# Reordering the closing slot and tail of the fused attention and FFN kernel, with the last row's down-projection, residual add and store done in two column halves

A Trainium2 kernel in raw Bass, reviewed for correctness before it was run.

## The reference

~~~python
import numpy as np
import jax
import jax.numpy as jnp
def _softmax(x, axis=-1):
    return jax.nn.softmax(x, axis=axis)
def _gelu(x):
    return jax.nn.gelu(x, approximate=True)
def _silu(x):
    return jax.nn.silu(x)
def _sigmoid(x):
    return jax.nn.sigmoid(x)
def _layernorm(x, axis=-1, eps=1e-05):
    m = jnp.mean(x, axis=axis, keepdims=True)
    v = jnp.var(x, axis=axis, keepdims=True)
    return (x - m) / jnp.sqrt(v + eps)
def _scatter_add(tgt, idx, src, axis=0):
    return tgt.at[idx].add(src)
def _segment_sum(src, seg, n):
    return jax.ops.segment_sum(src, seg, n)
kernel_name = 'mk_flamingo_gated_d1_seqx_r4_356c52'
def setup_inputs(seed: int=0):
    np.random.seed(seed)
    _w = jnp.asarray
    def _rec_inputs():
        import jax
        import jax.numpy as jnp
        _rk = jax.random.key(seed)
        x = -0.000125 + 0.9999 * jax.random.normal(jax.random.fold_in(_rk, 1), (32, 128, 512), jnp.float32)
        _lenS = 128 - jax.random.randint(jax.random.fold_in(_rk, 7), (32,), 0, max(1, 128 // 4) + 1, jnp.int32)
        _lenS2 = 128 - jax.random.randint(jax.random.fold_in(_rk, 8), (32,), 0, max(1, 128 // 4) + 1, jnp.int32)
        _ctx_2048P = jax.random.normal(jax.random.fold_in(_rk, 11), (32, 16, 512), jnp.float32)
        _ctx_2048c = jax.random.dirichlet(jax.random.fold_in(_rk, 511), 0.3 * jnp.ones((16,), jnp.float32), (32, 128))
        _ctx_2048t = jnp.einsum('bsk,bkd->bsd', _ctx_2048c, _ctx_2048P)
        _ctx_2048t = _ctx_2048t * jax.lax.rsqrt(jnp.mean(jnp.square(_ctx_2048t)) + 1e-12) * 0.953939
        ctx_2048 = 1.72703e-05 + 1.00003 * (_ctx_2048t + 0.3 * jax.random.normal(jax.random.fold_in(_rk, 611), (32, 128, 512), jnp.float32))
        _g = jax.random.normal(jax.random.fold_in(_rk, 9001), (2, 1), jnp.float32)
        _g = jnp.sign(_g) * jnp.maximum(jnp.abs(_g), 1.0) + (_g == 0) * 1.0
        g_xattn = _g[0]
        g_ffn = _g[1]
        return (x, ctx_2048, g_xattn, g_ffn)
    x, ctx_2048, g_xattn, g_ffn = _rec_inputs()
    def _L0_xattn_setup():
        import jax, jax.numpy as jnp
        import numpy as np
        DIM = 512
        NH = 16
        HD = DIM // NH
        EPS = 1e-06
        IMG_LEN = 257
        def rms_norm(x, w, eps=EPS):
            xf = x.astype(jnp.float32)
            y = xf * jax.lax.rsqrt(jnp.mean(xf * xf, axis=-1, keepdims=True) + eps)
            return y.astype(x.dtype) * w
        def linear(x, w, b):
            return jnp.einsum('blc,oc->blo', x, w) + b
        def attention(q, k, v):
            scale = 1.0 / jnp.sqrt(jnp.asarray(HD, q.dtype))
            scores = jnp.einsum('bqhd,bkhd->bhqk', q, k) * scale
            probs = jax.nn.softmax(scores, axis=-1)
            return jnp.einsum('bhqk,bkhd->bqhd', probs, v)
        key = jax.random.key(seed)
        ks = jax.random.split(key, 12)
        B, L = (2, 2048)
        s = 0.02
        inp = {'x': jax.random.normal(ks[0], (B, L, DIM), jnp.float32), 'context': jax.random.normal(ks[1], (B, 769, DIM), jnp.float32), 'q_w': jax.random.normal(ks[2], (DIM, DIM), jnp.float32) * s, 'q_b': jnp.zeros((DIM,), jnp.float32), 'k_w': jax.random.normal(ks[3], (DIM, DIM), jnp.float32) * s, 'k_b': jnp.zeros((DIM,), jnp.float32), 'v_w': jax.random.normal(ks[4], (DIM, DIM), jnp.float32) * s, 'v_b': jnp.zeros((DIM,), jnp.float32), 'k_img_w': jax.random.normal(ks[5], (DIM, DIM), jnp.float32) * s, 'k_img_b': jnp.zeros((DIM,), jnp.float32), 'v_img_w': jax.random.normal(ks[6], (DIM, DIM), jnp.float32) * s, 'v_img_b': jnp.zeros((DIM,), jnp.float32), 'o_w': jax.random.normal(ks[7], (DIM, DIM), jnp.float32) * s, 'o_b': jnp.zeros((DIM,), jnp.float32), 'norm_q_w': jnp.ones((DIM,), jnp.float32), 'norm_k_w': jnp.ones((DIM,), jnp.float32), 'norm_k_img_w': jnp.ones((DIM,), jnp.float32)}
        return inp
    _L0_xattn_all = _L0_xattn_setup()
    _L0_xattn_in = {k: v for k, v in _L0_xattn_all.items() if k in ('q_w', 'q_b', 'k_w', 'k_b', 'v_w', 'v_b', 'k_img_w', 'k_img_b', 'v_img_w', 'v_img_b', 'o_w', 'o_b', 'norm_q_w', 'norm_k_w', 'norm_k_img_w')}
    del _L0_xattn_all
    def _L0_ffn_setup():
        import jax, jax.numpy as jnp
        import numpy as np
        DIM = 512
        HIDDEN = 2048
        GROUP = 64
        def _ternary_weight(w, group_size):
            wb = w.astype(jnp.bfloat16)
            wg = wb.reshape(-1, group_size)
            scale = jnp.clip(jnp.mean(jnp.abs(wg), axis=-1, keepdims=True), 1e-08, None)
            q = jnp.clip(jnp.round(wg / scale), -1.0, 1.0)
            qs = (q * scale).reshape(w.shape).astype(w.dtype)
            return w + jax.lax.stop_gradient(qs - w)
        def _rms_norm(x):
            eps = jnp.asarray(jnp.finfo(x.dtype).eps, x.dtype)
            ms = jnp.mean(jnp.square(x), axis=-1, keepdims=True)
            return x * jax.lax.rsqrt(ms + eps)
        key = jax.random.key(seed)
        k_x, k_fc, k_proj = jax.random.split(key, 3)
        x = jax.random.normal(k_x, (4, 1024, DIM), dtype=jnp.float32)
        W_fc = jax.random.normal(k_fc, (HIDDEN, DIM), dtype=jnp.float32) / np.sqrt(DIM)
        W_proj = jax.random.normal(k_proj, (DIM, HIDDEN), dtype=jnp.float32) / np.sqrt(HIDDEN)
        return {'x': x, 'W_fc': W_fc, 'W_proj': W_proj}
    _L0_ffn_all = _L0_ffn_setup()
    _L0_ffn_in = {k: v for k, v in _L0_ffn_all.items() if k in ('W_fc', 'W_proj')}
    del _L0_ffn_all
    return {'x': x, 'ctx_2048': ctx_2048, 'g_xattn': g_xattn, 'g_ffn': g_ffn, 'L0_xattn_q_w': _L0_xattn_in['q_w'], 'L0_xattn_q_b': _L0_xattn_in['q_b'], 'L0_xattn_k_w': _L0_xattn_in['k_w'], 'L0_xattn_k_b': _L0_xattn_in['k_b'], 'L0_xattn_v_w': _L0_xattn_in['v_w'], 'L0_xattn_v_b': _L0_xattn_in['v_b'], 'L0_xattn_k_img_w': _L0_xattn_in['k_img_w'], 'L0_xattn_k_img_b': _L0_xattn_in['k_img_b'], 'L0_xattn_v_img_w': _L0_xattn_in['v_img_w'], 'L0_xattn_v_img_b': _L0_xattn_in['v_img_b'], 'L0_xattn_o_w': _L0_xattn_in['o_w'], 'L0_xattn_o_b': _L0_xattn_in['o_b'], 'L0_xattn_norm_q_w': _L0_xattn_in['norm_q_w'], 'L0_xattn_norm_k_w': _L0_xattn_in['norm_k_w'], 'L0_xattn_norm_k_img_w': _L0_xattn_in['norm_k_img_w'], 'L0_ffn_W_fc': _L0_ffn_in['W_fc'], 'L0_ffn_W_proj': _L0_ffn_in['W_proj']}
def reference(x, ctx_2048, g_xattn, g_ffn, L0_xattn_q_w, L0_xattn_q_b, L0_xattn_k_w, L0_xattn_k_b, L0_xattn_v_w, L0_xattn_v_b, L0_xattn_k_img_w, L0_xattn_k_img_b, L0_xattn_v_img_w, L0_xattn_v_img_b, L0_xattn_o_w, L0_xattn_o_b, L0_xattn_norm_q_w, L0_xattn_norm_k_w, L0_xattn_norm_k_img_w, L0_ffn_W_fc, L0_ffn_W_proj):
    import jax
    import jax.numpy as jnp
    def _L0_xattn_ref(x, context, q_w, q_b, k_w, k_b, v_w, v_b, k_img_w, k_img_b, v_img_w, v_img_b, o_w, o_b, norm_q_w, norm_k_w, norm_k_img_w):
        import jax, jax.numpy as jnp
        import numpy as np
        DIM = 512
        NH = 16
        HD = DIM // NH
        EPS = 1e-06
        IMG_LEN = 257
        def rms_norm(x, w, eps=EPS):
            xf = x.astype(jnp.float32)
            y = xf * jax.lax.rsqrt(jnp.mean(xf * xf, axis=-1, keepdims=True) + eps)
            return y.astype(x.dtype) * w
        def linear(x, w, b):
            return jnp.einsum('blc,oc->blo', x, w) + b
        def attention(q, k, v):
            scale = 1.0 / jnp.sqrt(jnp.asarray(HD, q.dtype))
            scores = jnp.einsum('bqhd,bkhd->bhqk', q, k) * scale
            probs = jax.nn.softmax(scores, axis=-1)
            return jnp.einsum('bhqk,bkhd->bqhd', probs, v)
        B, L, _ = x.shape
        ctx_img = context[:, :IMG_LEN]
        ctx_txt = context[:, IMG_LEN:]
        q = rms_norm(linear(x, q_w, q_b), norm_q_w).reshape(B, L, NH, HD)
        k = rms_norm(linear(ctx_txt, k_w, k_b), norm_k_w).reshape(B, -1, NH, HD)
        v = linear(ctx_txt, v_w, v_b).reshape(B, -1, NH, HD)
        k_img = rms_norm(linear(ctx_img, k_img_w, k_img_b), norm_k_img_w).reshape(B, -1, NH, HD)
        v_img = linear(ctx_img, v_img_w, v_img_b).reshape(B, -1, NH, HD)
        img_x = attention(q, k_img, v_img)
        txt_x = attention(q, k, v)
        out = (txt_x + img_x).reshape(B, L, DIM)
        return linear(out, o_w, o_b)
    def _L0_ffn_ref(x, W_fc, W_proj):
        import jax, jax.numpy as jnp
        import numpy as np
        DIM = 512
        HIDDEN = 2048
        GROUP = 64
        def _ternary_weight(w, group_size):
            wb = w.astype(jnp.bfloat16)
            wg = wb.reshape(-1, group_size)
            scale = jnp.clip(jnp.mean(jnp.abs(wg), axis=-1, keepdims=True), 1e-08, None)
            q = jnp.clip(jnp.round(wg / scale), -1.0, 1.0)
            qs = (q * scale).reshape(w.shape).astype(w.dtype)
            return w + jax.lax.stop_gradient(qs - w)
        def _rms_norm(x):
            eps = jnp.asarray(jnp.finfo(x.dtype).eps, x.dtype)
            ms = jnp.mean(jnp.square(x), axis=-1, keepdims=True)
            return x * jax.lax.rsqrt(ms + eps)
        w1 = _ternary_weight(W_fc, GROUP)
        h = jnp.einsum('bsd,hd->bsh', x, w1)
        h = jnp.square(jax.nn.relu(h))
        hn = _rms_norm(h)
        w2 = _ternary_weight(W_proj, GROUP)
        return jnp.einsum('bsh,dh->bsd', hn, w2)
    x = x + jnp.tanh(g_xattn[0]) * _L0_xattn_ref(_layernorm(x, axis=-1), ctx_2048, L0_xattn_q_w, L0_xattn_q_b, L0_xattn_k_w, L0_xattn_k_b, L0_xattn_v_w, L0_xattn_v_b, L0_xattn_k_img_w, L0_xattn_k_img_b, L0_xattn_v_img_w, L0_xattn_v_img_b, L0_xattn_o_w, L0_xattn_o_b, L0_xattn_norm_q_w, L0_xattn_norm_k_w, L0_xattn_norm_k_img_w)
    x = x + jnp.tanh(g_ffn[0]) * _L0_ffn_ref(_layernorm(x, axis=-1), L0_ffn_W_fc, L0_ffn_W_proj)
    return x
_drawn_inputs = setup_inputs
def setup_inputs(seed=0):
    import zlib
    import numpy as np
    out = dict(_drawn_inputs(seed))
    spreads = {'L0_xattn_q_b': (0.0, 0.1),
     'L0_xattn_k_b': (0.0, 0.1),
     'L0_xattn_v_b': (0.0, 0.1),
     'L0_xattn_k_img_b': (0.0, 0.1),
     'L0_xattn_v_img_b': (0.0, 0.1),
     'L0_xattn_o_b': (0.0, 0.1),
     'L0_xattn_norm_q_w': (1.0, 0.2),
     'L0_xattn_norm_k_w': (1.0, 0.2),
     'L0_xattn_norm_k_img_w': (1.0, 0.2)}
    factors = {}
    for name, (base, spread) in spreads.items():
        noise = np.random.default_rng([zlib.crc32(name.encode()), seed]).standard_normal(out[name].shape)
        drawn = base * np.exp(spread * noise) if base else spread * noise
        out[name] = jnp.asarray(drawn.astype(out[name].dtype))
    for name, factor in factors.items():
        out[name] = (out[name] * factor).astype(out[name].dtype)
    return out
~~~

## The kernel before

This version passed the check below.

Parts that the change does not touch are left out, as marked.

~~~python
from contextlib import ExitStack
import concourse.bass as bass
from concourse import mybir
F32 = mybir.dt.float32
F16 = mybir.dt.float16
BF16 = mybir.dt.bfloat16
ALU = mybir.AluOpType
ACT = mybir.ActivationFunctionType
AX = mybir.AxisListType
P = 128
LN_EPS = 1e-5
QK_EPS = 1e-6
FFN_EPS = 2.0 ** -23
TINY = 1e-30
GROUP = 64
TERNARY_CLIP = 1.001171767711639404296875e-08
X_SCALE = 2.0 ** 10
W_MAX = 2.0 ** 10
W_SUM = 2.0 ** 15
C_MAX = 2.0 ** 14
QK_SCALE = 2.0 ** 10
V_SCALE = 2.0 ** -18
LOG_P_SCALE = 9.70406052783923
R_MAX = 181.0
def gated_cross_attention_kernel(nc, x, ctx_t, gains, wq_t, wk_t, wv_t, wo_t, q_b, k_b, o_b, norm_q, norm_k, v_b,
                                 w_fc_t, w_proj_t, out):
    NT = x.shape[0]
    D = x.shape[2]
    C = D // P
    HID = w_fc_t.shape[2]
    M = HID // P
    HD = 32
    H = D // HD
    J = 4
    NG = NT // J
    R = 2 * P
    UP = 4
    LAG = 4
    NU = HID * D // (P * 512)
    HALVES = 11
    TD = 3
    TABS = 4
    TAHEAD = 3
    PR = 3
    assert C == 4 and M == 4 * UP and H == 16 and NT % J == 0
    stack = ExitStack()
    with stack:
        def sb(name, shape, dt=F32):
            return stack.enter_context(nc.sbuf_tensor(name, shape, dt))
        def sem(name):
            return stack.enter_context(nc.semaphore(name))
        def sems(name, n):
            return [sem(f"{name}{i}") for i in range(n)]
        score_pair = stack.enter_context(nc.psum_tensor("score_pair", [P, 1024], F32))
        score_ps = [score_pair[:, 0:512], score_pair[:, 512:1024]]
        score_ps += [stack.enter_context(nc.psum_tensor(f"score_ps{i}", [P, 512], F32)) for i in (2, 3)]
        k_ps, q_ps, v_ps = score_ps[0:3]
        up_pair = stack.enter_context(nc.psum_tensor("up_pair", [P, 1024], F32))
        up_ps, up_b = up_pair[:, 0:512], up_pair[:, 512:1024]
        mix_pair = stack.enter_context(nc.psum_tensor("mix_pair", [P, 1024], F32))
# ... lines 61 to 229 left out
        ones_b_ready, hpart_ready = sem("ones_b_ready"), sems("hpart_ready", 4)
        down_done, out_ready = (sem(n) for n in ("down_done", "out_ready"))
        block = stack.enter_context(nc.Block())
        def need(eng, s, n):
# ... lines 234 to 241 left out
        def ternary_place(p):
            if p < NU // 2:
                return w1[:, p // 2, p % 2 * 1024:(p % 2 + 1) * 1024]
            return w2[:, 2 * p - NU:2 * p - NU + 2, :].rearrange("p m d -> p (m d)")
        def ternary_stage(b):
            return (b, 2) if b < 4 else (2 + b % 2, 3 + (b - 4) // 2)
        @block.sync
        def _(sp):
# ... lines 250 to 287 left out
                need(sp, s_done, t)
                sp.dma_start_transpose(chunks(kt), flat(k_rows)).then_inc(kt_in, 16)
            def transpose_x1(t):
                sp.wait_ge(flo_ready, t + 1)
                need(sp, up_done, 2 * UP * (t // 2 - 1))
                sp.dma_start_transpose(ft[t // 2 % 2][:, :, t % 2 * P:(t % 2 + 1) * P], flat(x1_rows)).then_inc(ft_in, 16)
            def transpose_p(t, b):
                n = 4 * t + b
                sp.wait_ge(plo_ready, n + 1)
                if b == 0:
                    need(sp, alo_ready, t)
                else:
                    need(sp, pv_done, n - 3)
                sp.dma_start_transpose(chunks(pt[b]), flat(p_rows[n % PR])).then_inc(pt_in[b], 16)
            def transpose_at(t):
                sp.wait_ge(alo_ready, t + 1)
                need(sp, o_done, t)
                sp.dma_start_transpose(chunks(at), flat(at_rows)).then_inc(at_in, 16)
            def store(t, i):
                sp.wait_ge(out_ready, t + 1)
                sp.dma_start(out[bass.ds(t, 1), :, :], out_sb[i % 2][:, :]).then_inc(out_free[i % 2], 16)
            def last_transposes():
                t = NT - 1
                for b in range(4):
                    transpose_p(t, b)
                transpose_x1(t - 1)
                store(NT - LAG - 2, (NT - 2) % LAG)
                transpose_at(t)
                store(NT - LAG - 1, (NT - 1) % LAG)
                transpose_x1(t)
            def slot(t):
                s = t - 1
                if t < NT:
                    transpose_p(t, 0)
                    transpose_p(t, 1)
                    transpose_p(t, 2)
                if t + 3 < NT:
                    load_context(t + 3, (t + 3) % 2)
                if t < NT:
                    transpose_p(t, 3)
                if t + 1 < NT:
                    transpose_k(t + 1)
                    transpose_q(t + 1)
# ... lines 331 to 416 left out
            transpose_q(5)
            transpose_at(4)
            transpose_k(5)
            load_x(7, 3)
            transpose_x1(3)
            transpose_x(6)
            transpose_p(5, 0)
            transpose_p(5, 1)
            transpose_p(5, 2)
            transpose_p(5, 3)
            transpose_k(6)
            transpose_q(6)
            transpose_at(5)
            load_x(8, 0)
            transpose_x1(4)
            store(0, 0)
            load_context(8, 0)
            transpose_x(7)
            for t in range(6, NT - 1):
                slot(t)
            last_transposes()
            for i in range(LAG):
                store(NT - LAG + i, i)
            for i in range(2):
                sp.wait_ge(out_free[i], 16 * (NT // 2 + 1))
        @block.tensor
        def _(pe):
            def first_rows():
                pe.wait_ge(consts_ready, 5)
                pe.wait_ge(xn_ready, 1)
                for c in range(C):
                    last = nc.tensor.transpose(tr_a[:, c * P:(c + 1) * P], xn[:, c * P:(c + 1) * P], ident[:, :])
                last.then_inc(xt_done, 1)
            def project(dst, hi, lo, w, done):
                for c in range(C):
                    col = slice(c * P, (c + 1) * P)
                    nc.tensor.matmul(dst[:, :], hi[:, col], w_hi[w][:, c, :], start=(c == 0), stop=False)
                    nc.tensor.matmul(dst[:, :], hi[:, col], w_lo[w][:, c, :], start=False, stop=False)
                    last = nc.tensor.matmul(dst[:, :], lo[:, col], w_hi[w][:, c, :], start=False, stop=(c == C - 1))
                last.then_inc(done, 1)
            def project_first(dst, rows, w, done):
                pe.wait_ge(stage_in[w], 16)
                for c in range(C):
                    last = nc.tensor.matmul(dst[:, :], rows[:, c * P:(c + 1) * P], stage[w][:, c * D:(c + 1) * D],
                                            start=(c == 0), stop=(c == C - 1))
                last.then_inc(done, 1)
            def first_query():
                pe.wait_ge(xt_first_ready, 1)
                project_first(q_ps, xt_first, 0, q_done)
            def first_key():
                pe.wait_ge(ctx_in[0], 16)
                project_first(k_ps, ctx_sb[0], 1, k_done)
            def first_value():
                pe.wait_ge(ctx_in[0], 16)
                project_first(v_ps, ctx_sb[0], 2, v_done)
            def spread(dst, column, done, eye=ident):
                nc.tensor.matmul(dst[:, 0:P], column.to_broadcast([P, P]), eye[:, :], start=True, stop=True).then_inc(done, 1)
            def ffn_up(g, j, f, dst, banks=2):
                t, i, n = J * g + j, (j // 2 + 1) % 2, UP * (j % 2) + f
                if n == 0:
                    pe.wait_ge(ft_in, 16 * t)
                need(pe, relu_ready, piece(t, f) - banks + 1)
                if piece(t, f) == 0:
                    pe.wait_ge(tern_ready, NU // 2)
                    pe.wait_ge(raw_ready, HALVES)
                if t == J and f == 0:
                    pe.wait_ge(tscale_ready, 2 * NU)
                if f == 1 and j % 2 == 0 and g < NG:
                    need(pe, hms_ready, pairs_before(g, j))
                for u in range(2):
                    m = 2 * n + u
                    half = slice(u * R, (u + 1) * R)
                    for c in range(C):
                        w = w1[:, c, m * P:(m + 1) * P]
                        nc.tensor.matmul(dst[:, half], w, ft[i][:, c, :], start=(c == 0), stop=False)
                        last = nc.tensor.matmul(dst[:, half], w, ft[i][:, C + c, :], start=False, stop=(c == C - 1))
                last.then_inc(up_done, 1)
            def ffn_down(t, blocks, dst):
                i = t // 2 % 2
                if 0 in blocks and dst is mix_ps:
                    pe.wait_ge(attn_ready, min(2 * NT, 2 * (t + LAG) + 2))
                for m in blocks:
                    if t % 2 == 0 and m % 2 == 0:
                        pe.wait_ge(hlo_ready, UP * (t - t % 2) + m // 2 + 1)
                    if t == 0:
                        pe.wait_ge(tern_ready, (NU + m) // 2 + 1)
                    row = slice(m * R + t % 2 * P, m * R + t % 2 * P + P)
                    nc.tensor.matmul(dst[:, :], ht_hi[i][:, row], w2[:, m, :], start=(m == 0), stop=False)
                    last = nc.tensor.matmul(dst[:, :], ht_lo[i][:, row], w2[:, m, :], start=False, stop=(m == M - 1))
                    if m == M - 1:
                        last.then_inc(down_done, 1)
            def square_sums(t):
                pe.wait_ge(hsum_ready, 2 * UP * (t // 2 + 1))
                pe.wait_ge(relu_ready, UP * (t + 2))
                for i in range(2):
                    nc.tensor.matmul(up_ps[:, i:i + 1], hh_sum[:, i * P:(i + 1) * P], ones_col[:, :], start=True,
                                     stop=True).then_inc(hss_done, 1)
            def square_sums_split(t):
                if t == 2:
                    pe.wait_ge(ones_b_ready, 1)
                pe.wait_ge(hpart_ready[3], t // 2)
                pe.wait_ge(relu_ready, UP * (t + 2))
                for i in range(2):
                    for n in range(3):
                        last = nc.tensor.matmul(up_ps[:, i:i + 1], hh_parts[:, n, i * P:(i + 1) * P], ones_b[:, 0:1],
                                                start=(n == 0), stop=(n == 2))
                    last.then_inc(hss_done, 1)
            def group_sum(n, dst):
                nc.tensor.matmul(dst, group_mean[:, :], abs_w[n // 2 % TABS][:, n % 2 * 512:(n % 2 + 1) * 512], start=True,
                                 stop=True).then_inc(gsum_done, 1)
            def ternary_pair(p, t=0):
# ... lines 528 to 533 left out
                if p < NU // 2:
                    need(pe, attn_ready, 2 * t - 1)
                    for k in range(8):
                        last = nc.tensor.matmul(fc_ps[:, 16 * p + 2 * k:16 * p + 2 * k + 2], abs_w[p % TABS][:, k * P:(k + 1) * P],
                                                group_mean[:, 0:P:GROUP], start=True, stop=True)
                    last.then_inc(fc_cols, 1)
            def ternary_half(n):
                pe.wait_ge(abs_ready, n // 2 + 1)
                pe.wait_ge(tscale_ready, n)
                group_sum(n, up_b)
            def scores(t):
# ... lines 545 to 551 left out
                for u in range(4):
                    col = slice(u * P, (u + 1) * P)
                    for n, (q, k) in enumerate(((qt_hi, kt_hi), (qt_hi, kt_lo), (qt_lo, kt_hi))):
                        for b in range(4):
                            row = slice(b * HD, (b + 1) * HD)
                            last = nc.tensor.matmul(score_ps[b][:, col], q[row, col], k[row, col], start=(n == 0),
                                                    stop=(n == 2))
                last.then_inc(s_done, 1)
            def values(t):
                need(pe, x1_ready, t)
                need(pe, out_ready, t - LAG)
                if t == 0:
                    pe.wait_ge(attn_set, 2)
# ... lines 565 to 567 left out
                for b in range(4):
                    pe.wait_ge(pt_in[b], 16 * t + 16)
                    for u in range(4):
                        h = 4 * u + b
                        q = slice(u * P, (u + 1) * P)
                        dst = pv_ps[b // 2][:, b % 2, u, :]
                        nc.tensor.matmul(dst, pt[b][:, 0, q], v_hi[:, h, :], start=True, stop=False)
                        nc.tensor.matmul(dst, pt[b][:, 0, q], v_lo[:, h, :], start=False, stop=False)
                        last = nc.tensor.matmul(dst, pt[b][:, 1, q], v_hi[:, h, :], start=False, stop=True)
                    last.then_inc(pv_done, 1)
            def wide_values(t):
                need(pe, x1_ready, t)
                need(pe, out_ready, t - LAG)
                for b in range(4):
                    pe.wait_ge(pt_in[b], 16 * t + 16)
# ... lines 583 to 586 left out
                    for u in range(4):
# ... lines 588 to 591 left out
                        last = nc.tensor.matmul(dst[:, 0:HD + 1], pt[b][:, 1, q], v_hi[:, h, :], start=False, stop=True)
                    last.then_inc(pv_done, 1)
            def project_out(t):
                if t == 0:
                    pe.wait_ge(w_lo_ready[3], 1)
# ... lines 597 to 606 left out
            def spread_fc_top():
                pe.wait_ge(fc_top_part, 1)
                spread(mix_ps, fc_top[:, :], fc_top_spread)
            def spread_weight(s, dst):
                pe.wait_ge(w_top_part[s], 1)
# ... lines 612 to 616 left out
            def constant_row():
# ... lines 618 to 620 left out
                for c in range(C):
                    last = nc.tensor.matmul(tr_a[:, :], vb_wide[:, c, :], stage[3][:, c * D:(c + 1) * D], start=(c == 0),
                                            stop=(c == C - 1))
                last.then_inc(wov_done, 1)
            def next_keys(t):
                pe.wait_ge(plo_ready, 4 * t + 1)
                pe.wait_ge(clo_ready, t + 1)
                if t == 0:
                    pe.wait_ge(w_lo_ready[1], 1)
                project(k_ps, ct_hi, ct_lo, 1, k_done)
            def next_queries(t):
                pe.wait_ge(plo_ready, 4 * t + 2)
# ... lines 633 to 641 left out
            def next_context(t):
                pe.wait_ge(attn_ready, 2 * t + 2)
                pe.wait_ge(ctx_part_ready, t + 3)
                spread(tr_a, ctx_part[:, :], ctx_spread, ident_b)
            def warm(n, t=0):
                pe.wait_ge(w_hi_ready, 1)
                need(pe, attn_ready, 2 * t - 1)
                for _ in range(n):
                    nc.tensor.matmul(mix_ps[:, 0:384], group_mean[:, :], warm_rows, start=True, stop=True)
            def slot(t):
                s = t - 1
                g, j = s // J, s % J
                more = not last_slot(t)
                scores(t)
                ffn_down(s - LAG, range(4, 12), mix_ps)
                project_out(s)
                ffn_up(g, j, 0, up_b)
                ffn_down(s - LAG, range(12, 15), mix_ps)
                if more:
                    next_keys(t)
                ffn_down(s - LAG, range(15, 16), mix_ps)
                if s % 2 == 0:
                    square_sums_split(s - LAG)
                if more:
                    next_queries(t)
                    ffn_up(g, j, 1, up_ps)
                    next_values(t)
                wide_values(t)
                ffn_up(g, j, 2, up_b)
                if more:
                    ffn_up(g, j, 3, up_ps)
                if t + 2 < NT:
                    next_context(t)
                ffn_down(s + 1 - LAG, range(0, 4 if more else 16), mix_ps)
            def closing_slot():
                t, s, g = NT - 1, NT - 2, NG - 1
                scores(t)
                ffn_down(s - LAG, range(4, 12), mix_ps)
                project_out(s)
                ffn_down(s - LAG, range(12, 15), mix_ps)
                ffn_up(g, 2, 0, up_b)
                square_sums(s - LAG)
                ffn_down(s - LAG, range(15, 16), mix_ps)
                pe.wait_ge(plo_ready, 4 * t + 1)
                ffn_down(t - LAG, range(0, 12), k_ps)
                ffn_up(g, 2, 1, up_ps)
                ffn_down(t - LAG, range(12, 16), k_ps)
                ffn_up(g, 2, 2, up_b)
                values(t)
                ffn_up(g, 2, 3, up_ps)
                ffn_up(g, 3, 0, up_b)
                ffn_up(g, 3, 1, up_ps)
                project_out(t)
                pe.wait_ge(out_ready, NT - LAG)
                ffn_down(NT - LAG, range(0, 4), k_ps)
                ffn_up(g, 3, 2, up_b)
                ffn_down(NT - LAG, range(4, 8), k_ps)
                ffn_up(g, 3, 3, up_ps)
            def last_piece(n):
                ffn_up(NG, n // UP, n % UP, score_ps[1 + n % 3], 3)
            spread_context(0, up_b)
            first_rows()
            spread_weight(0, up_b)
            spread_weight(1, up_b)
            first_query()
            first_key()
            spread_weight(2, up_b)
            spread_weight(3, up_ps)
            spread_context(1, up_ps[:, P:2 * P])
            first_value()
            scores(0)
            constant_row()
            ternary_pair(0)
            next_keys(0)
            next_queries(0)
            next_values(0)
            values(0)
            warm(5, 1)
            next_context(0)
            ternary_pair(1, 1)
# ... lines 722 to 726 left out
            ternary_pair(4, 1)
            project_out(0)
            next_keys(1)
            next_queries(1)
            values(1)
            ternary_pair(5, 2)
            next_context(1)
# ... lines 734 to 736 left out
            scores(2)
            project_out(1)
            next_keys(2)
            next_queries(2)
            spread_fc_top()
            next_values(2)
            ternary_pair(8)
            values(2)
            next_context(2)
            ternary_pair(9)
# ... lines 747 to 750 left out
            ffn_up(0, 2, 0, up_ps, 1)
            project_out(2)
            ternary_half(22)
            ffn_up(0, 2, 1, up_ps, 1)
# ... lines 755 to 760 left out
            ternary_half(24)
            values(3)
            next_values(3)
            next_context(3)
# ... lines 765 to 771 left out
            warm(4, 4)
            project_out(3)
            ternary_half(27)
            next_keys(4)
# ... lines 776 to 778 left out
            next_values(4)
            values(4)
            ternary_half(29)
            ffn_up(0, 3, 2, up_ps, 1)
            ffn_down(0, range(0, 4), mix_ps)
            next_context(4)
            ternary_half(30)
            ffn_up(0, 3, 3, up_ps, 1)
            ternary_half(31)
            ffn_down(0, range(4, 12), mix_ps)
            scores(5)
            project_out(4)
            ffn_up(1, 0, 0, up_b)
            square_sums(0)
            ffn_up(1, 0, 1, up_ps)
            next_keys(5)
            next_queries(5)
            ffn_down(0, range(12, 15), mix_ps)
            ffn_down(0, range(15, 16), mix_ps)
            ffn_up(1, 0, 2, up_b)
            next_values(5)
            values(5)
            ffn_up(1, 0, 3, up_ps)
            next_context(5)
            ffn_down(1, range(0, 4), mix_ps)
            for t in range(6, NT - 1):
                slot(t)
            closing_slot()
            last_piece(0)
            ffn_down(NT - LAG, range(8, 12), k_ps)
            last_piece(1)
            ffn_down(NT - LAG, range(12, 16), k_ps)
            square_sums(NT - LAG)
            pe.wait_ge(x1_ready, NT)
            for n in range(2, 6):
                last_piece(n)
                ffn_down(NT - 3, range(4 * n - 8, 4 * n - 4), tr_a)
            last_piece(6)
            last_piece(7)
            pe.wait_ge(out_ready, NT - LAG)
            ffn_down(NT - 2, range(0, 16), mix_ps)
            square_sums(NT - 2)
            pe.wait_ge(out_ready, NT - 2)
            ffn_down(NT - 1, range(0, 16), tr_a)
        @block.scalar
        def _(act):
            def copy_hi(dst, src, done, scale=1.0):
                nc.scalar.activation(dst, src, ACT.Copy, scale=scale).then_inc(done, 1)
            def x_first():
                act.wait_ge(xt_done, 1)
                copy_hi(xt_first, tr_a[:, :], xt_first_ready)
            def x_hi(t):
                act.wait_ge(xn_ready, t + 1)
                need(act, xt_in, 16 * (t - 1))
                copy_hi(x_rows[:, 0, :], xn[:, :], xhi_ready)
            def q_hi(t):
                act.wait_ge(qrms_ready, t + 1)
                need(act, qt_in, 16 * t)
                nc.scalar.activation(q_rows[:, 0, :], q_raw[:, :], ACT.Identity, scale=q_rms[:, :]).then_inc(qhi_ready, 1)
            def k_hi(t):
                act.wait_ge(kw_ready, t + 1)
                act.wait_ge(krms_ready, t + 1)
                need(act, kt_in, 16 * t)
                nc.scalar.activation(k_rows[:, 0, :], k_weighted[:, :], ACT.Identity,
                                     scale=k_rms[:, :]).then_inc(khi_ready, 1)
# ... lines 844 to 871 left out
            def halves(g, j, f):
                k, n = piece(J * g + j, f), UP * (j % 2) + f
                act.wait_ge(relu_ready, k + 1)
                nc.scalar.activation(ht_hi[(j // 2 + 1) % 2][:, n * 512:(n + 1) * 512], h_sb[k % 3][:, :],
                                     ACT.Square).then_inc(hhi_ready, 1)
                act.wait_ge(hhi_ready, k + 1)
# ... lines 878 to 915 left out
            def exps(t, b):
# ... lines 917 to 919 left out
                for u in range(4):
                    rows = score_ps[b][:, u * P:(u + 1) * P]
                    last = nc.scalar.activation(rows, rows, ACT.Exp, scale=exp_scale[:, :],
                                                bias=exp_bias[:, 4 * b + u:4 * b + u + 1])
                last.then_inc(exp_ready, 1)
            def probs_hi(t, b):
                act.wait_ge(exp_ready, 4 * t + b + 1)
# ... lines 927 to 1240 left out
        def _(dve):
# ... lines 1242 to 1258 left out
            def context_max(t, par, times):
                dve.wait_ge(ctx_in[par], 16 * times)
                need(dve, ctx_spread, t)
                nc.vector.tensor_reduce(ctx_part[:, :], ctx_sb[par][:, :], AX.X, ALU.max,
                                        apply_absolute_value=True).then_inc(ctx_part_ready, 1)
            def context_top(t, spread=tr_a):
                dve.wait_ge(ctx_spread, t + 1)
                need(dve, ctx_step_ready, 3 * t - 1)
# ... lines 1267 to 1307 left out
            def q_out(t):
# ... lines 1309 to 1312 left out
                nc.vector.scalar_tensor_tensor(out=q_raw[:, :], in0=q_ps[:, :],
                                               scalar=q_unscale[:, :] if t else 1.0 / X_SCALE, in1=qb_sb[:, :],
                                               op0=ALU.mult, op1=ALU.add).then_inc(qraw_ready, 1)
            def k_out(t):
                dve.wait_ge(k_done, t + 1)
                if t == 0:
                    dve.wait_ge(kb_in_ready, 16)
                need(dve, klo_ready, t)
                nc.vector.scalar_tensor_tensor(out=k_raw[:, :], in0=k_ps[:, :],
                                               scalar=k_unscale[:, :] if t else 1.0, in1=kb_sb[:, :],
                                               op0=ALU.mult, op1=ALU.add).then_inc(kraw_ready, 1)
            def v_lo_of(t):
                dve.wait_ge(vhi_ready, t + 1)
                if t == 0:
                    dve.wait_ge(v_scale_ready, 1)
                need(dve, pv_done, 4 * t)
                nc.vector.scalar_tensor_tensor(out=v_lo[:, :, 0:HD], in0=v_ps[:, :].rearrange("p (h d) -> p h d", d=HD),
                                               scalar=V_SCALE if t else v_scale_first[:, :], in1=v_hi[:, :, 0:HD], op0=ALU.mult,
                                               op1=ALU.subtract).then_inc(vlo_ready, 1)
            def ffn_out(g, j, src):
                dve.wait_ge(down_done, J * g + j - LAG + 1)
                dve.wait_ge(hgain_ready, pairs_before(g, j))
                dve.wait_ge(out_free[j % 2], 16 * (2 * g - 1 + j // 2))
                nc.vector.scalar_tensor_tensor(out=out_sb[j % 2][:, :], in0=src[:, :], scalar=h_gain[:, j % 2:j % 2 + 1],
                                               in1=x1[j][:, :], op0=ALU.mult, op1=ALU.add).then_inc(out_ready, 1)
            def hidden_mean_square(g, j):
                n = pairs_before(g, j)
                dve.wait_ge(hss_done, 2 * n)
                nc.vector.tensor_scalar(h_ms[:, :], up_ps[:, 0:2], ms_scale[:, :], FFN_EPS, ALU.mult,
                                        ALU.add).then_inc(hms_ready, 1)
            def hidden_split(t):
                if t == 2:
                    dve.wait_ge(tern_ready, NU)
                dve.wait_ge(hsum_ready, 2 * UP * (t // 2 + 1))
                need(dve, hss_done, t if t > 2 else 0)
                nc.vector.tensor_copy(hh_parts[:, 0, :], hh_sum[:, 0:R]).then_inc(hpart_ready[0], 1)
                dve.wait_ge(hpart_ready[0], t // 2)
                nc.vector.tensor_tensor(hh_sum[:, 0:R], hh_sum[:, 0:R], hh_parts[:, 0, :],
                                        ALU.subtract).then_inc(hpart_ready[1], 1)
                dve.wait_ge(hpart_ready[1], t // 2)
                nc.vector.tensor_copy(hh_parts[:, 1, :], hh_sum[:, 0:R]).then_inc(hpart_ready[2], 1)
                dve.wait_ge(hpart_ready[2], t // 2)
                nc.vector.tensor_tensor(hh_parts[:, 2, :], hh_sum[:, 0:R], hh_parts[:, 1, :],
                                        ALU.subtract).then_inc(hpart_ready[3], 1)
            def ternary_mask(p):
                dve.wait_ge(tscale_ready, 2 * p + 2)
                if p < NU // 2:
# ... lines 1360 to 1384 left out
            def score_top(t, b):
                n, heads = 4 * t + b, slice(4 * b, 4 * b + 4)
                dve.wait_ge(s_done, t + 1)
                if n == 0:
# ... lines 1389 to 1394 left out
                nc.vector.tensor_scalar(exp_bias[:, heads], m_top[:, heads], minus_scale[:, :], LOG_P_SCALE, ALU.mult,
                                        ALU.add).then_inc(bias_ready, 1)
            def probs_lo(t, b):
                n = 4 * t + b
# ... lines 1399 to 1402 left out
            def x1_out(t, j):
                dve.wait_ge(o_done, t + 1)
                dve.wait_ge(xb_ready, t + 1)
                need(dve, out_ready, t - LAG + 1)
                nc.vector.scalar_tensor_tensor(out=x1[j][:, :], in0=o_ps[:, :], scalar=o_unscale[t % 3][:, :], in1=x_sb[j][:, :],
                                               op0=ALU.mult, op1=ALU.add).then_inc(x1_ready, 1)
            def x1_stats(t, j):
                dve.wait_ge(x1_ready, t + 1)
                need(dve, x1n_ready, t)
                row_stats(x1[j][:, :], ln2_raw, ln2_mv, ln2_in, ln2_ready, t)
            def attention(t, i):
                inv = p_inv[:, 8 * i:8 * i + 8].rearrange("p (b u) -> p b u", u=4)
# ... lines 1415 to 1421 left out
            def wide_attention(t, i):
# ... lines 1423 to 1427 left out
                nc.vector.tensor_tensor(rows, wide_ps[i][:, :, :, 0:HD],
                                        pv_lo[:, i],
                                        ALU.add).then_inc(attn_sum, 1)
                dve.wait_ge(pinv_ready, 2 * t + i + 1)
                dve.wait_ge(attn_sum, 2 * (t - 6) + i + 1)
# ... lines 1433 to 1475 left out
            def ffn_scales():
                dve.wait_ge(fc_top_spread, 1)
                nc.vector.tensor_reduce(fc_top_all[:, :], mix_ps[:, 0:P], AX.X, ALU.max).then_inc(fc_top_ready, 1)
                dve.wait_ge(fc_top_ready, 1)
                chain(nc.vector.tensor_scalar(tmp_c[:, 1:2], fc_top_all[:, :], TERNARY_CLIP, D * X_SCALE / R_MAX, ALU.max, ALU.mult))
# ... lines 1481 to 1587 left out
            def constants():
# ... lines 1589 to 1592 left out
                nc.vector.memset(group_mean[GROUP:P, GROUP:P], 0.5 / GROUP).then_inc(consts_ready, 1)
                nc.vector.memset(tmp_c[:, 0:1], 0.0).then_inc(out_free[0], 16)
                nc.vector.memset(tmp_c[:, 1:2], 0.0).then_inc(out_free[1], 16)
            attention_constants()
            context_max(0, 0, 1)
# ... lines 1598 to 1814 left out
            probs_lo(5, 2)
            probs_lo(5, 3)
            q_out(6)
            ffn_out(1, 0, mix_ps)
            x1_out(4, 0)
            k_lo(6)
            x1_stats(4, 0)
            q_lo(6)
            attention(5, 0)
            attention(5, 1)
            v_lo_of(6)
            normed_lo(4)
            attention_lo(5)
            context_top(7)
            context_scale(7, 1)
            x_lo(7)
            for t in range(6, NT - 1):
                slot(t)
            closing_slot()
            hidden_mean_square(NG, 0)
            ffn_out(NG, 0, k_ps)
            ffn_out(NG, 1, tr_a)
            hidden_mean_square(NG, 2)
            ffn_out(NG, 2, mix_ps)
            ffn_out(NG, 3, tr_a)
        @block.gpsimd
        def _(pool):
            def norm_rows(t, src, pair, pair_ready, rstd, rstd_ready, dst, done):
                count = t + 1
                if t == 0:
                    pool.wait_ge(consts_ready, 5)
                pool.wait_ge(pair_ready, 4 * t + 4)
                need(pool, done, t)
                nc.gpsimd.tensor_tensor(rstd[:, :], pair[:, 1:2], minus_half[:, 0:1], ALU.pow).then_inc(rstd_ready, 1)
                pool.wait_ge(consts_ready, 5)
                pool.wait_ge(rstd_ready, count)
                nc.gpsimd.tensor_scalar(dst, src, pair[:, 0:1], rstd[:, :], ALU.add, ALU.mult).then_inc(done, 1)
            def rms(t, ss, ss_ready, ms, ms_ready, scale, out_rms, done, used):
                count, before = t + 1, t
                pool.wait_ge(consts_ready, 5)
                pool.wait_ge(ss_ready, count)
                need(pool, used, before)
                nc.gpsimd.tensor_scalar(ms[:, :], ss[:, :], scale ** -2 / D, QK_EPS * scale ** -2, ALU.mult,
                                        ALU.add).then_inc(ms_ready, 1)
                pool.wait_ge(ms_ready, count)
                nc.gpsimd.tensor_tensor(out_rms[:, :], ms[:, :], minus_half[:, 0:1], ALU.pow).then_inc(done, 1)
# ... lines 1861 to 1876 left out
            def hidden_lo(g, j, f):
                k = piece(J * g + j, f)
                n = UP * (j % 2) + f
                i = (j // 2 + 1) % 2
                rows = slice(n * 512, (n + 1) * 512)
                pool.wait_ge(hhi_ready, k + 1)
                pool.wait_ge(h_ready, k + 1)
                pool.wait_ge(hlo_ready, k)
                nc.gpsimd.tensor_tensor(ht_lo[i][:, rows], h_sb[k % 3][:, :], ht_hi[i][:, rows],
                                        ALU.subtract).then_inc(hlo_ready, 1)
            def hidden_sum(g, j, f):
# ... lines 1888 to 1891 left out
                need(pool, hsum_ready, 2 * UP * pairs_before(g, j) + n - 1)
                nc.gpsimd.tensor_tensor(hh_sum[:, :], hh_sum[:, :], hh_sb[f % 2][:, :], ALU.add).then_inc(hsum_ready, 1)
                if n == 2 * UP - 1:
                    pool.wait_ge(hsum_ready, 2 * UP * pairs_before(g, j) + n)
                    nc.gpsimd.tensor_tensor(hh_sum[:, 0:R], hh_sum[:, 0:R], hh_sum[:, R:2 * R], ALU.add).then_inc(hsum_ready, 1)
            def hidden_gain(g, j):
                n = pairs_before(g, j)
# ... lines 1899 to 1902 left out
                pool.wait_ge(hrms_ready, n)
                nc.gpsimd.tensor_scalar(h_gain[:, :], h_rms[:, :], out_gain[:, :], 1.0, ALU.mult,
                                        ALU.mult).then_inc(hgain_ready, 1)
            def x1_norm(t, j):
                need(pool, flo_ready, t)
                norm_rows(t, x1[j][:, :], ln2_in, ln2_ready, ln2_rstd, ln2_rstd_ready, x1n[:, :], x1n_ready)
            def rows_plus_constant(t, j):
                if t == 0:
                    pool.wait_ge(setup_dve, 1)
                nc.gpsimd.tensor_tensor(x_sb[j][:, :], x_sb[j][:, :], o_const[:, :], ALU.add).then_inc(xb_ready, 1)
            def closing_slot():
                t, s, g = NT - 1, NT - 2, NG - 1
                hidden_lo(g, 1, 3)
                hidden_sum(g, 1, 3)
# ... lines 1917 to 2050 left out
def kernel(x, ctx_2048, g_xattn, g_ffn, L0_xattn_q_w, L0_xattn_q_b, L0_xattn_k_w, L0_xattn_k_b, L0_xattn_v_w,
# ... lines 2052 to 2076 left out
    args = {n: nc.dram_tensor(f"in_{n}", a.shape, mybir.dt.from_np(a.dtype), kind="ExternalInput").ap()
            for n, a in ins.items()}
    out = nc.dram_tensor("out", x.shape, F32, kind="ExternalOutput").ap()
# ... lines 2080 to 2083 left out
~~~

## The change

The change shortens the kernel's tail. In the closing slot the last attention (`values`, `project_out`) is issued earlier on the tensor engine. The down-projections of rows 29 and 30 move to `mix_ps` and `tr_a`, so they interleave with the last up-projection pieces. Row 31's down-projection goes to `k_ps` in two 256-column halves, so that the residual add and store of the first half overlap the matmuls of the second.

~~~diff
--- before.py
+++ after.py
@@ -305,8 +305,12 @@
                 sp.dma_start_transpose(chunks(at), flat(at_rows)).then_inc(at_in, 16)
             def store(t, i):
                 sp.wait_ge(out_ready, t + 1)
                 sp.dma_start(out[bass.ds(t, 1), :, :], out_sb[i % 2][:, :]).then_inc(out_free[i % 2], 16)
+            def store_half(i):
+                cols = slice(i * (D // 2), (i + 1) * (D // 2))
+                sp.wait_ge(out_ready, NT + i)
+                sp.dma_start(out[NT - 1, :, cols], out_sb[1][:, cols]).then_inc(out_free[1], 16)
             def last_transposes():
                 t = NT - 1
                 for b in range(4):
                     transpose_p(t, b)
@@ -434,12 +438,14 @@
             transpose_x(7)
             for t in range(6, NT - 1):
                 slot(t)
             last_transposes()
-            for i in range(LAG):
+            for i in range(LAG - 1):
                 store(NT - LAG + i, i)
             for i in range(2):
-                sp.wait_ge(out_free[i], 16 * (NT // 2 + 1))
+                store_half(i)
+            for i in range(2):
+                sp.wait_ge(out_free[i], 16 * (NT // 2 + 1 + i))
         @block.tensor
         def _(pe):
             def first_rows():
                 pe.wait_ge(consts_ready, 5)
@@ -490,9 +496,9 @@
                         w = w1[:, c, m * P:(m + 1) * P]
                         nc.tensor.matmul(dst[:, half], w, ft[i][:, c, :], start=(c == 0), stop=False)
                         last = nc.tensor.matmul(dst[:, half], w, ft[i][:, C + c, :], start=False, stop=(c == C - 1))
                 last.then_inc(up_done, 1)
-            def ffn_down(t, blocks, dst):
+            def ffn_down(t, blocks, dst, cols=slice(0, 512)):
                 i = t // 2 % 2
                 if 0 in blocks and dst is mix_ps:
                     pe.wait_ge(attn_ready, min(2 * NT, 2 * (t + LAG) + 2))
                 for m in blocks:
@@ -500,10 +506,10 @@
                         pe.wait_ge(hlo_ready, UP * (t - t % 2) + m // 2 + 1)
                     if t == 0:
                         pe.wait_ge(tern_ready, (NU + m) // 2 + 1)
                     row = slice(m * R + t % 2 * P, m * R + t % 2 * P + P)
-                    nc.tensor.matmul(dst[:, :], ht_hi[i][:, row], w2[:, m, :], start=(m == 0), stop=False)
-                    last = nc.tensor.matmul(dst[:, :], ht_lo[i][:, row], w2[:, m, :], start=False, stop=(m == M - 1))
+                    nc.tensor.matmul(dst[:, cols], ht_hi[i][:, row], w2[:, m, cols], start=(m == 0), stop=False)
+                    last = nc.tensor.matmul(dst[:, cols], ht_lo[i][:, row], w2[:, m, cols], start=False, stop=(m == M - 1))
                     if m == M - 1:
                         last.then_inc(down_done, 1)
             def square_sums(t):
                 pe.wait_ge(hsum_ready, 2 * UP * (t // 2 + 1))
@@ -684,20 +690,21 @@
                 ffn_down(s - LAG, range(15, 16), mix_ps)
                 pe.wait_ge(plo_ready, 4 * t + 1)
                 ffn_down(t - LAG, range(0, 12), k_ps)
                 ffn_up(g, 2, 1, up_ps)
+                values(t)
                 ffn_down(t - LAG, range(12, 16), k_ps)
                 ffn_up(g, 2, 2, up_b)
-                values(t)
                 ffn_up(g, 2, 3, up_ps)
                 ffn_up(g, 3, 0, up_b)
+                project_out(t)
                 ffn_up(g, 3, 1, up_ps)
-                project_out(t)
                 pe.wait_ge(out_ready, NT - LAG)
                 ffn_down(NT - LAG, range(0, 4), k_ps)
                 ffn_up(g, 3, 2, up_b)
                 ffn_down(NT - LAG, range(4, 8), k_ps)
                 ffn_up(g, 3, 3, up_ps)
+                ffn_down(NT - 3, range(0, 4), mix_ps)
             def last_piece(n):
                 ffn_up(NG, n // UP, n % UP, score_ps[1 + n % 3], 3)
             spread_context(0, up_b)
             first_rows()
@@ -808,19 +815,20 @@
             ffn_down(NT - LAG, range(8, 12), k_ps)
             last_piece(1)
             ffn_down(NT - LAG, range(12, 16), k_ps)
             square_sums(NT - LAG)
+            for n in range(2, 5):
+                last_piece(n)
+                ffn_down(NT - 3, range(4 * n - 4, 4 * n), mix_ps)
             pe.wait_ge(x1_ready, NT)
-            for n in range(2, 6):
+            for n in range(5, 8):
                 last_piece(n)
-                ffn_down(NT - 3, range(4 * n - 8, 4 * n - 4), tr_a)
-            last_piece(6)
-            last_piece(7)
-            pe.wait_ge(out_ready, NT - LAG)
-            ffn_down(NT - 2, range(0, 16), mix_ps)
+                ffn_down(NT - 2, range(4 * n - 20, 4 * n - 16), tr_a)
+            ffn_down(NT - 2, range(12, 16), tr_a)
             square_sums(NT - 2)
-            pe.wait_ge(out_ready, NT - 2)
-            ffn_down(NT - 1, range(0, 16), tr_a)
+            pe.wait_ge(out_ready, NT - LAG + 1)
+            ffn_down(NT - 1, range(0, 16), k_ps, slice(0, D // 2))
+            ffn_down(NT - 1, range(0, 16), k_ps, slice(D // 2, D))
         @block.scalar
         def _(act):
             def copy_hi(dst, src, done, scale=1.0):
                 nc.scalar.activation(dst, src, ACT.Copy, scale=scale).then_inc(done, 1)
@@ -1334,8 +1342,15 @@
                 dve.wait_ge(hgain_ready, pairs_before(g, j))
                 dve.wait_ge(out_free[j % 2], 16 * (2 * g - 1 + j // 2))
                 nc.vector.scalar_tensor_tensor(out=out_sb[j % 2][:, :], in0=src[:, :], scalar=h_gain[:, j % 2:j % 2 + 1],
                                                in1=x1[j][:, :], op0=ALU.mult, op1=ALU.add).then_inc(out_ready, 1)
+            def last_out(i):
+                cols = slice(i * (D // 2), (i + 1) * (D // 2))
+                dve.wait_ge(down_done, NT + i)
+                dve.wait_ge(hgain_ready, NT // 2)
+                dve.wait_ge(out_free[1], 16 * (NT // 2))
+                nc.vector.scalar_tensor_tensor(out=out_sb[1][:, cols], in0=k_ps[:, cols], scalar=h_gain[:, 1:2],
+                                               in1=x1[3][:, cols], op0=ALU.mult, op1=ALU.add).then_inc(out_ready, 1)
             def hidden_mean_square(g, j):
                 n = pairs_before(g, j)
                 dve.wait_ge(hss_done, 2 * n)
                 nc.vector.tensor_scalar(h_ms[:, :], up_ps[:, 0:2], ms_scale[:, :], FFN_EPS, ALU.mult,
@@ -1832,12 +1847,13 @@
                 slot(t)
             closing_slot()
             hidden_mean_square(NG, 0)
             ffn_out(NG, 0, k_ps)
-            ffn_out(NG, 1, tr_a)
+            ffn_out(NG, 1, mix_ps)
             hidden_mean_square(NG, 2)
-            ffn_out(NG, 2, mix_ps)
-            ffn_out(NG, 3, tr_a)
+            ffn_out(NG, 2, tr_a)
+            last_out(0)
+            last_out(1)
         @block.gpsimd
         def _(pool):
             def norm_rows(t, src, pair, pair_ready, rstd, rstd_ready, dst, done):
                 count = t + 1
~~~

## The check

The check is the build for the chip, then a run in the instruction-level simulator with its race detector on. The run must end, and the outputs must be finite and agree with the reference within bounds. The ways it can end:

A. it passes
B. a data race: two accesses to the same memory (SBUF, PSUM or DRAM) that nothing orders, a PSUM bank conflict among them
C. a semaphore race: a wait that different increments can meet, or an increment or clear that is not ordered with a wait and can change what the wait sees
D. deadlock or hang: instructions wait on each other for ever, whether the build finds the cycle, the simulator stops, or the run times out
E. NaN or inf turns up in an output or on the way
F. wrong values: finite, but they differ from the reference by more than the check allows
G. a read of memory that was never written or still holds another tile's data, or an access out of bounds
H. the build refuses the kernel: no space, an operand or instruction that the hardware rules do not allow, or a check of the builder such as low-precision accumulation
I. the chip stops the program with an error

## The review, before the run

With NT = 32 and LAG = 4, the tail handles rows 28 to 31. The risks are PSUM reuse, the new counts, and the moved PE work against engine orders that are not shown.

**Row 31 in `k_ps` (least trusted place).** The PE issues `ffn_down(NT - 1, range(0, 16), k_ps, slice(0, D // 2))` and then the same call for `slice(D // 2, D)`, with no wait between them.
- The first call raises `down_done` to 32. `last_out(0)` waits on `dve.wait_ge(down_done, NT + i)` and reads `k_ps[:, 0:256]` on VectorE.
- The PE is then free to run the 32 matmuls that write `k_ps[:, 256:512]`.
- `k_ps` is `score_ps[0]`, which is `score_pair[:, 0:512]` in fp32: 2 KiB, exactly one bank. Both accesses cover all 128 partitions.
- The columns are disjoint but the bank is the same. The Trainium skill's PSUM page says a TensorE write and a VectorE access to one bank and quadrant collide even at different columns, and must be guarded by bank.
- The waits of `last_out(0)` on `hgain_ready` and `out_free[1]` depend only on earlier work. None is raised by the second half, and the PE never waits for `out_ready` 32. The overlap is the purpose of the split.
- Elsewhere the kernel appears to keep this rule. `ternary_pair` holds its `fc_ps` writes behind `need(pe, attn_ready, 2 * t - 1)`, and each `pv_ps` half seems to have its own bank.

**Accumulation flags.** The second half's `start=True` clears written bits over the whole bank but not the data. The first half is already complete, so its values survive.

**`down_done`.** Rows 0 to 30 give 31 and the two halves give 32 and 33. `ffn_out(NG, 2, tr_a)` waits for 31; `last_out` waits for 32 and 33. Correct.

**`out_ready`.** Rows 28, 29 and 30 give 29, 30 and 31, and the halves give 32 and 33, matching `store_half`. The PE's wait for 29 releases `k_ps` after row 28 was read.

**`out_free[1]`.** The initial 16, fifteen odd-row stores and two halves make 18 × 16 = 288. The final wait at i = 1 is 16 × (16 + 1 + 1) = 288. Both half stores may be in flight, but only the full total is awaited. `last_out` waits for 256, already met before `store_half(0)` can exist.

**`out_sb[1]` and `out`.** `store_half(0)` reads columns 0–255 while `last_out(1)` writes 256–511. The bytes are disjoint, as are the DRAM ranges, and shapes agree at [128, 256].

**Row 29 in `mix_ps`.** Its first block waits for `attn_ready` = min(64, 68) = 64, so attention 31 has left the bank. Blocks 0–4 come in the closing slot, then 4–8, 8–12 and 12–16 for n = 2, 3, 4. `ht` readiness was established by the row 28 blocks issued earlier.

**Row 30 in `tr_a`.** `x1_ready` 32 frees the bank. Blocks are 0–4, 4–8 and 8–12 for n = 5, 6, 7, then 12–16. The `hlo_ready` wait after `last_piece(5)` reaches 122, produced by pieces 0 and 1. No wait asks for an up-projection not yet issued.

**`up_ps`.** `square_sums(30)` keeps the same waits against the read by `hidden_mean_square(NG, 0)`. No ordering wait was dropped.

**Moved closing work.** `values(31)` now precedes blocks 12–16 of row 27. Its visible waits are `x1_ready` 31, `out_ready` 27 and `pt_in`, none of which inherently needs row 27. `project_out(31)` now precedes `ffn_up(7, 3, 1)`. A deadlock could follow if ScalarE or VectorE took later relu or row 27 work before the attention chain. Those bodies are not shown, but ordinary slots also run the values before `f = 2`, so some doubt remains.

**Numerics.** Each column has the same products in the same order.

Chances: A 9%, B 79%, C 2%, D 7%, E 0.5%, F 1%, G 0.5%, H 0.5%, I 0.5%.

Forecast: B.

## The result

The version failed with a data race.

~~~text
PsumBankConflict: PSUM bank conflict (core 0): DVE READ(score_pair) and the earlier PE WRITE(score_pair) both use PSUM bank 0, partitions 0-31, and nothing orders them: the earlier instruction is PE instruction #7549 and engine DVE is only synchronized with PE instructions through #7528. Two engines may not access one 2048-byte PSUM bank within the same 32-partition quadrant at the same time, reads included and whether or not their bytes overlap (here partitions 0-127 on PE and 0-127 on DVE): the bank is one single-ported RAM per partition and the hardware does not arbitrate. On trn2 the NEFF runs to completion and NRT reports TRAINIUM_NC_ERROR_TYPE_PSUM_COLLISION (NRT_EXEC_COMPLETED_WITH_ERR, code 1004), a colliding read can return corrupted data and a colliding Activation or DVE write is mostly dropped; measured for every pairing of a PE write, an Activation read or write and a DVE read or write in one block, clean across quadrants and across banks. Order the two with a semaphore wait, or put them on different banks. (neuron-cc's scheduler fences such pairs, in a pass concourse does not run; Tile serializes the accesses to each PSUM bank.)
Prior Instruction I-9885 :  PE Matmult out=[dt.float32@score_pair_set+256:[[1024, 128], [1, 256]]] in=[dt.bfloat16@w2_set+5376:[[8192, 128], [1, 256]], dt.float16@big_set+10880:[[16384, 128], [1, 128]]] start_tensor_calc=False stop_tensor_calc=False tile_size=(128, 128) tile_position=(0, 0) 
Current Instruction I-17769 : DVE TensorScalarPtr wait:S[out_free1]>=256 out=[dt.float32@out_sb1_set:[[512, 128], [1, 256]]] in=[dt.float32@score_pair_set:[[1024, 128], [1, 256]], dt.float32@h_gain_set+1:[[2, 128], [1, 1]], dt.float32@x1_3_set:[[512, 128], [1, 256]]] op0=AluOpType.mult reverse0=False op1=AluOpType.add reverse1=False apply_transpose=False is_tensor_scalar_addr=False is_scalar_tensor_tensor=True is_tensor_tensor_scan=False negate_second_output=False  update:S[out_ready]++1
~~~

## The repair

A later version passed the same check. Against the failing version:

~~~diff
--- before.py
+++ after.py
@@ -821,19 +821,20 @@
                 ffn_down(NT - 3, range(4 * n - 4, 4 * n), mix_ps)
             pe.wait_ge(x1_ready, NT)
             for n in range(5, 8):
                 last_piece(n)
                 ffn_down(NT - 2, range(4 * n - 20, 4 * n - 16), tr_a)
             ffn_down(NT - 2, range(12, 16), tr_a)
             square_sums(NT - 2)
             pe.wait_ge(out_ready, NT - LAG + 1)
             ffn_down(NT - 1, range(0, 16), k_ps, slice(0, D // 2))
-            ffn_down(NT - 1, range(0, 16), k_ps, slice(D // 2, D))
+            pe.wait_ge(relu_ready, UP * NT - 1)
+            ffn_down(NT - 1, range(0, 16), score_ps[1], slice(D // 2, D))
         @block.scalar
         def _(act):
             def copy_hi(dst, src, done, scale=1.0):
                 nc.scalar.activation(dst, src, ACT.Copy, scale=scale).then_inc(done, 1)
             def x_first():
                 act.wait_ge(xt_done, 1)
                 copy_hi(xt_first, tr_a[:, :], xt_first_ready)
             def x_hi(t):
                 act.wait_ge(xn_ready, t + 1)
@@ -1342,19 +1343,19 @@
                 dve.wait_ge(hgain_ready, pairs_before(g, j))
                 dve.wait_ge(out_free[j % 2], 16 * (2 * g - 1 + j // 2))
                 nc.vector.scalar_tensor_tensor(out=out_sb[j % 2][:, :], in0=src[:, :], scalar=h_gain[:, j % 2:j % 2 + 1],
                                                in1=x1[j][:, :], op0=ALU.mult, op1=ALU.add).then_inc(out_ready, 1)
             def last_out(i):
                 cols = slice(i * (D // 2), (i + 1) * (D // 2))
                 dve.wait_ge(down_done, NT + i)
                 dve.wait_ge(hgain_ready, NT // 2)
                 dve.wait_ge(out_free[1], 16 * (NT // 2))
-                nc.vector.scalar_tensor_tensor(out=out_sb[1][:, cols], in0=k_ps[:, cols], scalar=h_gain[:, 1:2],
+                nc.vector.scalar_tensor_tensor(out=out_sb[1][:, cols], in0=score_ps[i][:, cols], scalar=h_gain[:, 1:2],
                                                in1=x1[3][:, cols], op0=ALU.mult, op1=ALU.add).then_inc(out_ready, 1)
             def hidden_mean_square(g, j):
                 n = pairs_before(g, j)
                 dve.wait_ge(hss_done, 2 * n)
                 nc.vector.tensor_scalar(h_ms[:, :], up_ps[:, 0:2], ms_scale[:, :], FFN_EPS, ALU.mult,
                                         ALU.add).then_inc(hms_ready, 1)
             def hidden_split(t):
                 if t == 2:
                     dve.wait_ge(tern_ready, NU)
~~~

## Which parts matter

Each of these was run through the same check:

- only the part of the repair at lines 830 to 830 (from `ffn_down(NT - 1, range(0, 16), k_ps, slice(D // 2, D))`) of the failing version: gave wrong values ("output 0 (32, 128, 512): relative error 8.550e-02 (under 2e-2 is asked for); farthest at (31, 114, 478): 1.8482846021652222 for -1.2466602325439453")
- only the part of the repair at lines 1351 to 1351 (from `nc.vector.scalar_tensor_tensor(out=out_sb[1][:, cols], in0=k_ps[:, col`) of the failing version: failed with a data race, as before

## Why

**The fault.** Row 31's down-projection was split by columns inside one PSUM bank. The tensor engine issues, with no wait between them:

- `ffn_down(NT - 1, range(0, 16), k_ps, slice(0, D // 2))`
- `ffn_down(NT - 1, range(0, 16), k_ps, slice(D // 2, D))`

`k_ps` is `score_ps[0]`, that is `score_pair[:, 0:512]` in fp32. That is 2048 bytes per partition, so both column halves lie in bank 0 on all 128 partitions.

**Order of events.** The last matmul of the first call raises `down_done` to 32. In `last_out(0)`, `dve.wait_ge(down_done, NT + i)` is then met, and VectorE reads `k_ps[:, 0:256]`. Its other two waits, on `hgain_ready` and `out_free[1]`, concern earlier work. Nothing makes the tensor engine hold its second call until that read ends, and nothing makes the read wait for the second call.

**The message, decoded.**
- The prior PE write goes to `score_pair_set+256`, columns 256 to 511. Its `w2` offset is 5376 = 10 × 512 + 256, which is block m = 10 of the second half.
- The DVE instruction reads `score_pair_set` from column 0 and takes `h_gain_set+1`. It waits for `S[out_free1]>=256`, and 16 × 16 = 256. This is `last_out(0)`.
- For t = 31 none of the `if` waits in `ffn_down` applies, so the second call is 32 bare matmuls. The 21st is the `ht_hi` matmul of m = 10, and 7549 − 7528 = 21. PE instruction #7528 therefore fits the first call's last matmul, the one that raises `down_done`.

**What the repair does.** The part at line 830 sends the second half to `score_ps[1]`, which is `score_pair[:, 512:1024]`, bank 1. The tensor engine then writes nothing to bank 0 after `down_done` reaches 32, so the read of bank 0 has no partner to collide with. This removes the conflict and keeps the overlap; it does not merely hide it.

The part at line 1351 makes `last_out(i)` read `score_ps[i]`, so that the second half is fetched from where it now lands.

**What the partial runs decide.** With line 830 alone no race was reported but the values were wrong, farthest at column 478 of row 31. In that version `last_out(1)` still reads `k_ps[:, 256:512]`. By the code, those columns last received row 28's down-projection, because a start flag clears written bits and not data. With line 1351 alone the race stayed, since both matmul halves still wrote bank 0. Line 830 cures the race, and line 1351 is the correction it then needs.

**The added wait.** `pe.wait_ge(relu_ready, UP * NT - 1)` waits for 127, apparently to free bank 1 from `last_piece(6)`. Before the first half is issued, `square_sums(NT - 2)` already waits for `UP * (t + 2)` = 4 × 32 = 128. By that arithmetic the new wait adds no ordering. Removing it alone was not run.

**Not involved.** The new counts in `store_half`, the final `out_free` waits and the moved closing-slot work stay as they were in the version that passes.

Keeping one bank and placing `pe.wait_ge(out_ready, NT)` between the two calls should also order the pair, at the cost of the overlap (not run).

## On a chip

It would do harm on a chip if the accesses coincide, and the code holds nothing back to prevent it. The Trainium skill's page "PSUM — Partial Sum Buffer" says a TensorE write and a VectorE read of one bank and quadrant are not arbitrated even at disjoint columns: the run ends with status 1004 and the read can return wrong data. No chip run of this kernel is shown.

## The review in hindsight

The review was right, and for the right reason. The deciding step was to treat the split by bank instead of by byte. It noted that there is "no wait between them", that `k_ps` is "2 KiB, exactly one bank", and that "The columns are disjoint but the bank is the same".

It then went through the other waits of `last_out(0)` and stated that none is raised by the second half. It also checked that "the PE never waits for `out_ready` 32". Together with the missing wait between the two calls, those checks leave nothing that orders the pair.

The neighbouring points also hold: the second start flag leaves the first half's data intact, and the `down_done`, `out_ready` and `out_free[1]` totals are correct. The later version keeps those counts and the reordered closing work, and it passes. The doubt left about deadlock came from bodies that are not printed and was marked as such.

## What to carry to other kernels

When a change splits a PSUM result by columns so that one engine drains the first part while the tensor engine fills the second, check which 2 KiB bank each part occupies; disjoint columns of one bank on the same partitions still conflict. Put the parts in different banks, or make the writer wait for the reader. When a part moves to another bank, check that the earlier users of that bank are ordered before it, and move its reader in the same edit: moving only the writer here removed the race and gave wrong values.
